# Expert layer: completion semaphores and throttle of the indirect DMAs that scatter token rows into expert slots, with the waits that depend on them

A Trainium2 kernel in raw Bass, reviewed for correctness before it was run.

## The reference

~~~python
import numpy as np
import jax
import jax.numpy as jnp
def _softmax(x, axis=-1):
    return jax.nn.softmax(x, axis=axis)
def _gelu(x):
    return jax.nn.gelu(x, approximate=True)
def _silu(x):
    return jax.nn.silu(x)
def _sigmoid(x):
    return jax.nn.sigmoid(x)
def _layernorm(x, axis=-1, eps=1e-05):
    m = jnp.mean(x, axis=axis, keepdims=True)
    v = jnp.var(x, axis=axis, keepdims=True)
    return (x - m) / jnp.sqrt(v + eps)
def _scatter_add(tgt, idx, src, axis=0):
    return tgt.at[idx].add(src)
def _segment_sum(src, seg, n):
    return jax.ops.segment_sum(src, seg, n)
kernel_name = 'mk_hybrid_d1_jaxref_r8_6d8276'
def setup_inputs(seed: int=0):
    np.random.seed(seed)
    _w = jnp.asarray
    def _L0_attn_a_setup():
        import jax, jax.numpy as jnp
        import numpy as np
        B, T, C = (8, 128, 256)
        def wkv(time_decay, time_first, k, v):
            w = -jnp.exp(time_decay)
            u = time_first
            b, t, c = k.shape
            k_t = jnp.transpose(k, (1, 0, 2))
            v_t = jnp.transpose(v, (1, 0, 2))
            def step(carry, kv):
                p, q, o = carry
                kt, vt = kv
                no = jnp.maximum(o, u + kt)
                A = jnp.exp(o - no)
                Bc = jnp.exp(u + kt - no)
                y = (A * p + Bc * vt) / (A * q + Bc)
                no2 = jnp.maximum(w + o, kt)
                A2 = jnp.exp(w + o - no2)
                B2 = jnp.exp(kt - no2)
                return ((A2 * p + B2 * vt, A2 * q + B2, no2), y)
            init = (jnp.zeros((b, c), k.dtype), jnp.zeros((b, c), k.dtype), jnp.full((b, c), -1e+38, k.dtype))
            _, y = jax.lax.scan(step, init, (k_t, v_t))
            return jnp.transpose(y, (1, 0, 2))
        key = jax.random.key(seed)
        k1, k2, k3, k4, k5 = jax.random.split(key, 5)
        x = jax.random.normal(k1, (B, T, C), dtype=jnp.float32)
        W_rvk = jax.random.normal(k2, (3 * C, C), dtype=jnp.float32) / np.sqrt(C).astype(np.float32)
        W_out = jax.random.normal(k3, (C, C), dtype=jnp.float32) / np.sqrt(C).astype(np.float32)
        time_decay = jax.random.normal(k4, (C,), dtype=jnp.float32) * 0.1
        time_first = jax.random.normal(k5, (C,), dtype=jnp.float32) * 0.1
        return {'x': x, 'W_rvk': W_rvk, 'W_out': W_out, 'time_decay': time_decay, 'time_first': time_first}
    _L0_attn_a_in = _L0_attn_a_setup()
    def _L0_attn_b_setup():
        import jax, jax.numpy as jnp
        import numpy as np
        B, S, HID, QK, H = (2, 256, 256, 256, 16)
        DK, DV = (QK // H, HID // H)
        EPS = 1e-05
        key = jax.random.key(seed)
        ks = jax.random.split(key, 8)
        sd = 1.0 / np.sqrt(HID)
        inp = {'x': jax.random.normal(ks[0], (B, S, HID), jnp.float32), 'wq': jax.random.normal(ks[1], (HID, QK), jnp.float32) * sd, 'bq': jnp.zeros((QK,), jnp.float32), 'wk': jax.random.normal(ks[2], (HID, QK), jnp.float32) * sd, 'bk': jnp.zeros((QK,), jnp.float32), 'wv': jax.random.normal(ks[3], (HID, HID), jnp.float32) * sd, 'bv': jnp.zeros((HID,), jnp.float32), 'wg': jax.random.normal(ks[4], (HID, HID), jnp.float32) * sd, 'bg': jnp.zeros((HID,), jnp.float32), 'wo': jax.random.normal(ks[5], (HID, HID), jnp.float32) * sd, 'bo': jnp.zeros((HID,), jnp.float32), 'gn_w': jnp.ones((HID,), jnp.float32), 'gn_b': jnp.zeros((HID,), jnp.float32), 'gamma': 1.0 - jnp.exp(jnp.linspace(-np.log(32.0), -np.log(512.0), H)).astype(jnp.float32)}
        return inp
    _L0_attn_b_in = _L0_attn_b_setup()
    def _L0_ffn_setup():
        import jax, jax.numpy as jnp
        import numpy as np
        B, T, D = (2, 128, 256)
        E, F, K = (64, 64, 4)
        S, HS = (2, 64 * 4)
        key = jax.random.key(seed)
        ks = jax.random.split(key, 9)
        s = 0.02
        f32 = jnp.float32
        return {'x': jax.random.normal(ks[0], (B, T, D), f32), 'router_w': jax.random.normal(ks[1], (D, E), f32) * s, 'router_bias': jnp.zeros((E,), f32), 'wg': jax.random.normal(ks[2], (E, D, F), f32) * s, 'wu': jax.random.normal(ks[3], (E, D, F), f32) * s, 'wd': jax.random.normal(ks[4], (E, F, D), f32) * s, 'swg': jax.random.normal(ks[5], (S, D, HS), f32) * s, 'swu': jax.random.normal(ks[6], (S, D, HS), f32) * s, 'swd': jax.random.normal(ks[7], (S, HS, D), f32) * s}
    _L0_ffn_in = _L0_ffn_setup()
    _d = {'L0_attn_a_x': _L0_attn_a_in['x'], 'L0_attn_a_W_rvk': _L0_attn_a_in['W_rvk'], 'L0_attn_a_W_out': _L0_attn_a_in['W_out'], 'L0_attn_a_time_decay': _L0_attn_a_in['time_decay'], 'L0_attn_a_time_first': _L0_attn_a_in['time_first'], 'L0_attn_b_wq': _L0_attn_b_in['wq'], 'L0_attn_b_bq': _L0_attn_b_in['bq'], 'L0_attn_b_wk': _L0_attn_b_in['wk'], 'L0_attn_b_bk': _L0_attn_b_in['bk'], 'L0_attn_b_wv': _L0_attn_b_in['wv'], 'L0_attn_b_bv': _L0_attn_b_in['bv'], 'L0_attn_b_wg': _L0_attn_b_in['wg'], 'L0_attn_b_bg': _L0_attn_b_in['bg'], 'L0_attn_b_wo': _L0_attn_b_in['wo'], 'L0_attn_b_bo': _L0_attn_b_in['bo'], 'L0_attn_b_gn_w': _L0_attn_b_in['gn_w'], 'L0_attn_b_gn_b': _L0_attn_b_in['gn_b'], 'L0_attn_b_gamma': _L0_attn_b_in['gamma'], 'L0_ffn_router_w': _L0_ffn_in['router_w'], 'L0_ffn_router_bias': _L0_ffn_in['router_bias'], 'L0_ffn_wg': _L0_ffn_in['wg'], 'L0_ffn_wu': _L0_ffn_in['wu'], 'L0_ffn_wd': _L0_ffn_in['wd'], 'L0_ffn_swg': _L0_ffn_in['swg'], 'L0_ffn_swu': _L0_ffn_in['swu'], 'L0_ffn_swd': _L0_ffn_in['swd']}
    _x0 = _d['L0_attn_a_x']
    _d['L0_attn_a_x'] = jax.random.normal(jax.random.fold_in(jax.random.key(seed), 1), (4, 1024, 256), dtype=_x0.dtype)
    del _x0
    return _d
def reference(L0_attn_a_x, L0_attn_a_W_rvk, L0_attn_a_W_out, L0_attn_a_time_decay, L0_attn_a_time_first, L0_attn_b_wq, L0_attn_b_bq, L0_attn_b_wk, L0_attn_b_bk, L0_attn_b_wv, L0_attn_b_bv, L0_attn_b_wg, L0_attn_b_bg, L0_attn_b_wo, L0_attn_b_bo, L0_attn_b_gn_w, L0_attn_b_gn_b, L0_attn_b_gamma, L0_ffn_router_w, L0_ffn_router_bias, L0_ffn_wg, L0_ffn_wu, L0_ffn_wd, L0_ffn_swg, L0_ffn_swu, L0_ffn_swd):
    def _L0_attn_a_ref(x, W_rvk, W_out, time_decay, time_first):
        import jax, jax.numpy as jnp
        import numpy as np
        B, T, C = (8, 128, 256)
        def wkv(time_decay, time_first, k, v):
            w = -jnp.exp(time_decay)
            u = time_first
            b, t, c = k.shape
            k_t = jnp.transpose(k, (1, 0, 2))
            v_t = jnp.transpose(v, (1, 0, 2))
            def step(carry, kv):
                p, q, o = carry
                kt, vt = kv
                no = jnp.maximum(o, u + kt)
                A = jnp.exp(o - no)
                Bc = jnp.exp(u + kt - no)
                y = (A * p + Bc * vt) / (A * q + Bc)
                no2 = jnp.maximum(w + o, kt)
                A2 = jnp.exp(w + o - no2)
                B2 = jnp.exp(kt - no2)
                return ((A2 * p + B2 * vt, A2 * q + B2, no2), y)
            init = (jnp.zeros((b, c), k.dtype), jnp.zeros((b, c), k.dtype), jnp.full((b, c), -1e+38, k.dtype))
            _, y = jax.lax.scan(step, init, (k_t, v_t))
            return jnp.transpose(y, (1, 0, 2))
        rvk = jnp.einsum('btc,dc->btd', x, W_rvk)
        r, v, k = jnp.split(rvk, 3, axis=-1)
        y = jax.nn.sigmoid(r) * wkv(time_decay, time_first, k, v)
        return jnp.einsum('btc,dc->btd', y, W_out)
    def _L0_attn_b_ref(x, wq, bq, wk, bk, wv, bv, wg, bg, wo, bo, gn_w, gn_b, gamma):
        import jax, jax.numpy as jnp
        import numpy as np
        B, S, HID, QK, H = (2, 256, 256, 256, 16)
        DK, DV = (QK // H, HID // H)
        EPS = 1e-05
        b, s, hid = x.shape
        h = gamma.shape[0]
        dk = wq.shape[1] // h
        dv = hid // h
        q = (x @ wq + bq).reshape(b, s, h, dk).transpose(0, 2, 1, 3)
        k = (x @ wk + bk).reshape(b, s, h, dk).transpose(0, 2, 1, 3)
        v = (x @ wv + bv).reshape(b, s, h, dv).transpose(0, 2, 1, 3)
        idx = jnp.arange(s)
        diff = idx[:, None] - idx[None, :]
        expn = jnp.maximum(diff, 0).astype(x.dtype)
        dmask = jnp.where(diff >= 0, gamma[:, None, None] ** expn, 0.0)
        scores = jnp.einsum('bhnd,bhmd->bhnm', q, k) * dmask
        ret = jnp.einsum('bhnm,bhmv->bhnv', scores, v)
        mean = ret.mean(axis=(2, 3), keepdims=True)
        var = ((ret - mean) ** 2).mean(axis=(2, 3), keepdims=True)
        norm = (ret - mean) * jax.lax.rsqrt(var + EPS)
        norm = norm * gn_w.reshape(h, dv)[None, :, None, :] + gn_b.reshape(h, dv)[None, :, None, :]
        ro = norm.transpose(0, 2, 1, 3).reshape(b, s, hid)
        gate = jax.nn.silu(x @ wg + bg)
        out = gate * ro @ wo + bo
        return out
    def _L0_ffn_ref(x, router_w, router_bias, wg, wu, wd, swg, swu, swd):
        import jax, jax.numpy as jnp
        import numpy as np
        B, T, D = (2, 128, 256)
        E, F, K = (64, 64, 4)
        S, HS = (2, 64 * 4)
        b, t, d = x.shape
        flat = x.reshape(b * t, d)
        n = flat.shape[0]
        logits = flat @ router_w
        scores = jax.nn.softmax(logits, axis=-1)
        _, topk_idx = jax.lax.top_k(logits + router_bias, K)
        topk_scores = jnp.take_along_axis(scores, topk_idx, axis=-1)
        topk_scores = topk_scores / topk_scores.sum(axis=-1, keepdims=True)
        comb = jnp.zeros((n, E), dtype=flat.dtype).at[jnp.arange(n)[:, None], topk_idx].set(topk_scores)
        g = jax.nn.silu(jnp.einsum('nd,edf->nef', flat, wg))
        u = jnp.einsum('nd,edf->nef', flat, wu)
        routed = jnp.einsum('ne,nef,efd->nd', comb, g * u, wd)
        sg = jax.nn.silu(jnp.einsum('nd,sdh->nsh', flat, swg))
        su = jnp.einsum('nd,sdh->nsh', flat, swu)
        shared = jnp.einsum('nsh,shd->nd', sg * su, swd)
        return (routed + shared).reshape(b, t, d)
    x = L0_attn_a_x
    x = x + _L0_attn_a_ref(_layernorm(x, axis=-1), L0_attn_a_W_rvk, L0_attn_a_W_out, L0_attn_a_time_decay, L0_attn_a_time_first)
    x = x + _L0_ffn_ref(_layernorm(x, axis=-1), L0_ffn_router_w, L0_ffn_router_bias, L0_ffn_wg, L0_ffn_wu, L0_ffn_wd, L0_ffn_swg, L0_ffn_swu, L0_ffn_swd)
    x = x + _L0_attn_b_ref(_layernorm(x, axis=-1), L0_attn_b_wq, L0_attn_b_bq, L0_attn_b_wk, L0_attn_b_bk, L0_attn_b_wv, L0_attn_b_bv, L0_attn_b_wg, L0_attn_b_bg, L0_attn_b_wo, L0_attn_b_bo, L0_attn_b_gn_w, L0_attn_b_gn_b, L0_attn_b_gamma)
    x = x + _L0_ffn_ref(_layernorm(x, axis=-1), L0_ffn_router_w, L0_ffn_router_bias, L0_ffn_wg, L0_ffn_wu, L0_ffn_wd, L0_ffn_swg, L0_ffn_swu, L0_ffn_swd)
    return x
_drawn_inputs = setup_inputs
def setup_inputs(seed=0):
    import zlib
    import numpy as np
    out = dict(_drawn_inputs(seed))
    spreads = {'L0_attn_b_bq': (0.0, 0.1),
     'L0_attn_b_bk': (0.0, 0.1),
     'L0_attn_b_bv': (0.0, 0.1),
     'L0_attn_b_bg': (0.0, 0.1),
     'L0_attn_b_bo': (0.0, 0.1),
     'L0_attn_b_gn_w': (1.0, 0.2),
     'L0_attn_b_gn_b': (0.0, 0.1),
     'L0_ffn_router_bias': (0.0, 0.8)}
    factors = {'L0_attn_a_time_decay': 2.845,
     'L0_attn_a_time_first': 3.613,
     'L0_ffn_router_w': 8.0,
     'L0_ffn_wg': 8.0,
     'L0_ffn_wu': 8.0,
     'L0_ffn_wd': 8.0}
    for name, (base, spread) in spreads.items():
        noise = np.random.default_rng([zlib.crc32(name.encode()), seed]).standard_normal(out[name].shape)
        drawn = base * np.exp(spread * noise) if base else spread * noise
        out[name] = jnp.asarray(drawn.astype(out[name].dtype))
    for name, factor in factors.items():
        out[name] = (out[name] * factor).astype(out[name].dtype)
    return out
~~~

## The kernel before

This version failed with a semaphore race:

~~~text
SemaphoreRace: Pool (I-6472) waits for semaphore $109 moe1_landed0 >= 16, which can be met by Pool (I-6460) (incremented it to 16) and also by Pool (I-6469) (incremented it to 64): on hardware the wait may pass after either.
~~~

Parts that the change does not touch are left out, as marked.

~~~python
from contextlib import ExitStack
import concourse.bass as bass
from concourse import mybir
P = 128
F32 = mybir.dt.float32
BF16 = mybir.dt.bfloat16
I32 = mybir.dt.int32
U32 = mybir.dt.uint32
ALU = mybir.AluOpType
ACT = mybir.ActivationFunctionType
AX_X = mybir.AxisListType.X
EPS = 1e-5
class Arena:
    def __init__(self, tensor, floats):
        self.tensor, self.floats, self.at = tensor, floats, 0
    def take(self, *shape, at=None):
        n = 1
        for s in shape:
            n *= s
        start = self.at if at is None else at
        assert start + n <= self.floats, (start, n, self.floats)
        if at is None:
# ... lines 23 to 31 left out
class Sems:
# ... lines 33 to 35 left out
    def __call__(self, name):
        if name not in self.known:
            self.known[name] = self.nc.alloc_semaphore(name=f"{self.phase}_{name}")
# ... lines 39 to 42 left out
class Chain:
    def __init__(self, engine, sem, per_turn=0, turn=0, before=0):
        self.engine, self.sem, self.n = engine, sem, 0
        self.base = per_turn * turn + before
    def step(self, instruction):
        self.n += 1
# ... lines 49 to 58 left out
def time_mix(nc, k, x, w_rvk, w_out, time_decay, time_first):
    B, T, C = x.shape
    TB = T // P
    CH = C // P
    N = 512
    BLK = N // P
    HALVES = B * T // N
    UNITS = HALVES * CH
    RING = 4
    R_MIN = 36.0
# ... lines 69 to 102 left out
    with ExitStack() as ctx:
        sem = Sems(nc, ctx, "mix")
        rkv = [[ctx.enter_context(nc.psum_tensor(f"mix_{g}{c}", [P, N], F32)) for g in "kvr"] for c in range(2)]
        banks = [ctx.enter_context(nc.psum_tensor(f"mix_{g}", [P, N], F32)) for g in ("tp", "op")]
        block = ctx.enter_context(nc.Block())
        def sums(engine, steps, n):
            b, h, c = place(n)
            i, before = n % RING, slice(h * N, (h + 1) * N)
            engine.wait_ge(sem("pq_ready"), n + 1)
            engine.wait_ge(sem("exp1"), n + 1)
            engine.tensor_tensor(num[:, i, :], wa[:, i, :], p[:, b % 2, c, before], ALU.mult)
            steps.step(engine.tensor_tensor(wa[:, i, :], wa[:, i, :], q[:, b % 2, c, before], ALU.mult))
            steps.step(engine.tensor_tensor(vs[:, i, :], wb[:, i, :], vs[:, i, :], ALU.mult))
            steps.settled()
# ... lines 117 to 261 left out
        def _(dve):
# ... lines 263 to 268 left out
            SETUP = 1 + 5 * CH
# ... lines 270 to 289 left out
            def differences(n):
                _, h, c = place(n)
                before, after = slice(h * N, (h + 1) * N), slice(h * N + 1, (h + 1) * N + 1)
                pk = rkv[n % 2][0]
                dve.wait_ge(sem("k_ready"), n + 1)
                steps.link(dve.tensor_tensor_scan(o[:, c, after], fall[:, c:c + 1].to_broadcast([P, N]), pk[:, :],
                                                  o[:, c, h * N:h * N + 1], ALU.add, ALU.max))
                dve.scalar_tensor_tensor(delta[:, n % RING, :], pk[:, :], decay[:, c:c + 1], o[:, c, before],
                                         ALU.add, ALU.subtract).then_inc(sem("k_free"), 1)
            def states(n):
# ... lines 300 to 340 left out
class Slots:
    TAIL = 8
    NOWHERE = 32768
    def __init__(self, nc, tokens, width, experts, choices):
# ... lines 345 to 347 left out
        self.x = [nc.dram_tensor(f"slots_x{turn}", (self.tiles * P, width + tail), F32, kind="Internal").ap()
                  for turn, tail in ((1, 0), (2, self.TAIL))]
        self.y = nc.dram_tensor("slots_y", (self.tiles * P, width), F32, kind="Internal").ap()
        self.y_of = nc.dram_tensor("pairs_y", (self.pairs, width), F32, kind="Internal").ap()
        self.expert = nc.dram_tensor("slots_expert", (self.tiles,), I32, kind="Internal").ap()
class Choices:
# ... lines 354 to 359 left out
    def gather(self, pool, t, under_way):
        self.free(pool, t)
        for i in range(self.K):
            before = self.K * (t - self.first) + i - under_way
            if before >= 0:
                turn, place = divmod(before // self.K, self.G)
                pool.wait_ge(self.sem(f"in{(self.first + place) % self.G}_{i % 2}"),
                             16 * (self.K // 2 * turn + before % self.K // 2 + 1))
            pool.indirect_dma_start(out=self.ring[:, t % self.G, i, :], in_=self.k.slots.y, out_offset=None,
                                    in_offset=bass.IndirectOffsetOnAxis(ap=self.k.slot[:, t, i:i + 1], axis=0))\
# ... lines 370 to 392 left out
def experts(nc, k, phase, turn, scatters, early, sum_tiles, router_w, router_bias, w_gu, w_d, sw_gu, sw_d, out=None):
    NT, D = k.res.shape[1], k.res.shape[2]
    E = router_w.shape[1]
    F = w_d.shape[1]
    K = 4
    KH = D // P
    BLK = 4
    N = BLK * P
    NB = NT // BLK
    SH = sw_d.shape[0] // P
    NX = k.slots.tiles
    slots = k.slots
    x_slots = slots.x[scatters]
    FB = early
    FFN_LATER = range(FB, NB)
    W = x_slots.shape[1]
    arena = k.arena
    arena.at = 0
    TRING, LRING, HRING = 4, 3, SH + 2
    xn = arena.take(NT, W)
    XN_END = arena.at
    sgu = arena.take(KH, 2 * SH * P)
    SGU_END = arena.at
# ... lines 416 to 425 left out
    wd = arena.take(E, D, at=0)
    arena.at = E * D
    wgu = arena.take(KH, E, 2 * F)
    slot, gate = k.slot, k.gate
    expert_row = arena.take(NX).bitcast(I32)
    at_experts = arena.at
    rstd = arena.take(NB, BLK)
    offset = arena.take(NB, BLK)
    if FFN_LATER:
        at_experts = arena.at
    count = arena.take(2, E)
    over = arena.take(E).bitcast(I32)
    rows = arena.take(2, E).bitcast(I32)
    fresh = arena.take(E)
    since = arena.take(E)
    shift = arena.take(E)
    place_of = arena.take(E)
    rows_of = arena.take(E)
    moved = arena.take(E)
    slot_f = arena.take(BLK * K)
    row = arena.take(BLK * K).bitcast(I32)
    within = arena.take(BLK * K).bitcast(I32)
    odd = arena.take(BLK * K).bitcast(I32)
    gate_max = arena.take(NT)
    gate_sum = arena.take(NT)
    tile_no = arena.take(2)
    tile_expert = arena.take(2)
    tile_expert_i = arena.take(2).bitcast(I32)
    sd = arena.take(SH, D)
    rw = arena.take(KH, E)
    bias = arena.take(BLK, E)
    stats = arena.take(BLK, 6)
    moments = arena.take(NB, BLK, 2)
    best = arena.take(BLK, 8)
    which = arena.take(BLK, 8).bitcast(U32)
    choices_of = arena.take(BLK, K)
    xnt += [arena.take(KH, N) for _ in range(TRING - 1)]
    sg = arena.take(2, N)
    sht = arena.take(HRING, N)
    assert arena.at <= k.ZERO_AT
    arena.at = at_experts
    XRING, XTRING, YRING, RING = (8, 2, 4, 8) if scatters else (5, 3, 4, 8)
    HTRING = 3 if scatters else 4
    xin = arena.take(XRING, 2, W)
    xt = arena.take(XTRING, 2 * KH * P)
    weights = arena.take(3, 2, KH, 2 * F)
    sig = arena.take(2, 2 * P)
    ht = arena.take(HTRING, 2 * P)
    wd_pair = arena.take(HTRING, D)
    ytile = arena.take(YRING, 2, D)
    if scatters:
        every_expert = arena.take(NX).bitcast(I32)
        hits = arena.take(4, K)
        target = arena.take(4)
        goes_to = every_expert
    elif out is None:
        assert arena.at <= k.ZERO_AT + 64
    G = 8
    if sum_tiles:
        arena.at = 0
        chosen_y = arena.take(G, K, D)
        late_sgu = arena.take(KH, 2 * SH * P)
        late_sd = arena.take(SH, D)
        late_xn = arena.take(max(len(FFN_LATER), 1), BLK, D)
        late_xnt = arena.take(2, KH * N).rearrange("p r (h n) -> p r h n", n=N)
        GRING, LATE_HRING = 3, 2 * SH
        late_sg = arena.take(GRING, N)
        late_sht = arena.take(LATE_HRING, N)
        assert arena.at <= E * D + 2 * KH * E * F
    AHEAD = 3
    LANDED = 16 * BLK * K
    UNDER_WAY = 4
    WD_LOADS = NB + 2
    assert 1 <= FB < NB - AHEAD + 2
    with ExitStack() as ctx:
        sem = Sems(nc, ctx, phase)
        wide = [ctx.enter_context(nc.psum_tensor(f"{phase}_wide{i}", [P, 2, N], F32)) for i in range(2)]
        narrow = [ctx.enter_context(nc.psum_tensor(f"{phase}_narrow{i}", [P, N], F32)) for i in range(4)]
        tp = narrow[0][:, :]
        down_ps = narrow[1][:, :].rearrange("p (j d) -> p j d", d=D)
        lg = narrow[2][:, 0:BLK * E].rearrange("p (j e) -> p j e", e=E)
        ranks = narrow[3][:, :].rearrange("p (j e) -> p j e", e=E)
        gate_ps = [wide[i][:, 0, :] for i in range(2)]
        up_ps = [wide[i][:, 1, :] for i in range(2)]
        def tp_of(n, h):
            return narrow[1][:, :] if n == 0 and h else tp
        handed = {"slots": sem("slots_handed"), "y": sem("y_handed")}
        def hand_over(engine, what):
            engine.sem_inc(handed[what], 1)
            engine.wait_ge(handed[what], 5)
        def route_sync(sp):
            sp.dma_start(rw, router_w.rearrange("(h p) n -> p h n", p=P)).then_inc(sem("rw"), 16)
            for j in range(BLK):
                sp.dma_start(bias[:, j, :], router_bias.rearrange("(o e) -> o e", o=1).to_broadcast([P, E]))\
                    .then_inc(sem("rw"), 16)
            sp.dma_start(sgu, sw_gu.rearrange("(h p) n -> p h n", p=P)).then_inc(sem("shared_w"), 16)
            sp.dma_start(sd, sw_d.rearrange("(j p) n -> p j n", p=P)).then_inc(sem("shared_w"), 16)
            sp.dma_start(wgu, w_gu.rearrange("(h p) e n -> p h e n", p=P)).then_inc(sem("wgu"), 16)
            def load_down(first, end):
                sp.dma_start(wd[0:F, first:end], w_d[first:end].rearrange("e f d -> f e d")).then_inc(k.wd_in, 16)
            assert XN_END % D == 0 and SGU_END % D == 0
            for n in range(NB):
                if n == NB - 2:
                    sp.wait_ge(sem("tile_expert"), 1)
                    sp.dma_start(slots.expert.rearrange("(p j) -> p j", j=2), tile_expert_i[0:NX // 2])\
                        .then_inc(sem("expert_out"), 16)
                    sp.wait_ge(sem("expert_out"), 16)
                    sp.dma_start(expert_row[0:1], slots.expert.rearrange("(o n) -> o n", o=1)).then_inc(sem("expert_in"), 16)
                if n == NB - 1:
                    sp.wait_ge(sem("gu_full"), SH * FB)
                    load_down(XN_END // D, SGU_END // D)
                    sp.wait_ge(sem("picks_done"), NB)
                    load_down(SGU_END // D, E)
                if n < NB - 1:
                    sp.wait_ge(sem(f"landed{n}"), LANDED)
                    load_down(BLK * n * W // D, BLK * (n + 1) * W // D)
            sp.wait_ge(sem("expert_in"), 16)
            sp.wait_ge(sem("wgu"), 16)
            hand_over(sp, "slots")
        def route_tensor(pe):
            def transposes(n, h):
                pe.wait_ge(sem("xn_done"), BLK * (n + 1))
                if n:
                    pe.wait_ge(sem("tp_read"), KH * n + h)
                for j in range(BLK):
                    last = pe.transpose(tp_of(n, h)[:, j * P:(j + 1) * P], xn[:, BLK * n + j, h * P:(h + 1) * P],
                                        k.ident[:, :])
                last.then_inc(sem("tp_full"), 1)
            def logits(n):
                pe.wait_ge(sem("tp_read"), KH * (n + 1))
                if n:
                    pe.wait_ge(sem("lg_copied"), n)
                for j in range(BLK):
                    for h in range(KH):
                        last = pe.matmul(lg[:, j, :], xnt[n % TRING][:, h, j * P:(j + 1) * P], rw[:, h, :],
                                         start=h == 0, stop=h == KH - 1)
                last.then_inc(sem("lg_full"), 1)
            def rank(n):
                pe.wait_ge(sem("chosen_ready"), n + 1)
                if n:
                    pe.wait_ge(sem("ranks_read"), n)
                pe.matmul(ranks[:, 0:BLK, :], k.tri_bf[:, :], chosen[:, :], start=True, stop=False, skip_group_check=True)
                for back in range(1, BLK):
                    pe.matmul(ranks[:, back:BLK, :], k.ones_bf[:, :], chosen[:, 0:(BLK - back) * E],
                              start=False, stop=back == BLK - 1, skip_group_check=True)
                for j in range(BLK):
                    last = pe.matmul(ranks[:, BLK, :], k.ones_bf[:, :], chosen[:, j * E:(j + 1) * E],
                                     start=j == 0, stop=j == BLK - 1, skip_group_check=True)
                last.then_inc(sem("ranked"), 1)
            def gate_up(n, j):
                q = SH * n + j
                pe.wait_ge(sem("tp_read"), KH * (n + 1))
                if q >= 2:
                    pe.wait_ge(sem("sht_ready"), q - 1)
                for bank, at in ((gate_ps[q % 2], j * P), (up_ps[q % 2], (SH + j) * P)):
                    for h in range(KH):
                        last = pe.matmul(bank[:, :], sgu[:, h, at:at + P], xnt[n % TRING][:, h, :],
                                         start=h == 0, stop=h == KH - 1)
                last.then_inc(sem("gu_full"), 1)
            def down(n, half):
                pe.wait_ge(sem("sht_ready"), SH * (n + 1))
                if n or half:
                    pe.wait_ge(sem("down_read"), 2 * n + half)
                for i in range(2):
                    at = (2 * half + i) * P
                    for m in range(SH):
                        last = pe.matmul(down_ps[:, i, :], sht[:, (SH * n + m) % HRING, at:at + P], sd[:, m, :],
                                         start=m == 0, stop=m == SH - 1)
                last.then_inc(sem("down_full"), 1)
            pe.wait_ge(k.const_ready, k.CONSTS)
            transposes(0, 0)
            transposes(0, 1)
            pe.wait_ge(sem("rw"), 16 * (1 + BLK))
            logits(0)
            transposes(1, 0)
            transposes(1, 1)
            rank(0)
            logits(1)
            transposes(2, 0)
            transposes(2, 1)
            pe.wait_ge(sem("shared_w"), 32)
            gate_up(0, 0)
            rank(1)
            logits(2)
            gate_up(0, 1)
# ... lines 611 to 655 left out
                q = SH * n + j
                act.wait_ge(sem("gu_full"), q + 1)
                if q >= 2:
                    act.wait_ge(sem("sht_ready"), q - 1)
                act.activation(sg[:, q % 2, :], gate_ps[q % 2][:, :], ACT.Silu).then_inc(sem("sg_ready"), 1)
            normalise(0, 2)
            keep_transposes(0, 0)
            keep_transposes(0, 1)
            normalise(1)
            keep_logits(0)
            keep_transposes(1, 0)
            keep_transposes(1, 1)
            normalise(2)
            keep_transposes(2, 0)
            keep_transposes(2, 1)
            keep_logits(1)
            silu(0, 0)
            normalise(3)
            keep_logits(2)
            silu(0, 1)
            for n in range(FB):
                a = n + AHEAD
                silu(n, 2)
                if a < NB:
                    keep_transposes(a, 0)
                silu(n, 3)
                if a < NB:
                    keep_transposes(a, 1)
                if n + 1 < FB:
                    silu(n + 1, 0)
                if a < NB:
                    keep_logits(a)
                if n + 1 < FB:
                    silu(n + 1, 1)
                if a + 1 < NB:
                    normalise(a + 1)
            act.preload_act_table(ACT.Exp)
            act.wait_ge(sem("gates_shifted"), 1)
            act.activation(gate, gate, ACT.Exp).then_inc(sem("gate_exps"), 1)
            act.wait_ge(sem("xn_done"), BLK * NB)
            act.wait_ge(sem("tp_read"), KH * NB)
            act.wait_ge(sem("lg_copied"), NB)
            act.wait_ge(sem("sg_ready"), SH * FB)
            act.wait_ge(sem("gate_exps"), 1)
            hand_over(act, "slots")
        def route_gpsimd(pool):
            pool.iota(tile_no[0:NX // 2], [[P, 2]], base=0, channel_multiplier=2 * P,
                      allow_small_or_imprecise_dtypes=True).then_inc(sem("tables"), 1)
            powers = Chain(pool, sem("power_steps"))
            def power(first, end):
                pool.wait_ge(sem("var_ready"), end)
                powers.link(pool.tensor_tensor(rstd[:, first:end], rstd[:, first:end],
                                               k.minus_half[:, 0:BLK * (end - first)].rearrange("p (n j) -> p n j", j=BLK),
                                               ALU.pow))
                pool.tensor_tensor(offset[:, first:end], offset[:, first:end], rstd[:, first:end], ALU.mult)\
                    .then_inc(sem("moments_ready"), end - first)
            if scatters:
                pool.iota(xn[:, :, D + K:D + 2 * K], [[K * P, NT], [1, K]], base=-slots.NOWHERE, channel_multiplier=K,
                          allow_small_or_imprecise_dtypes=True).then_inc(sem("tables"), 1)
            power(0, 1)
            power(1, 2)
            power(2, 5)
            pool.wait_ge(k.slots_zeroed, 16 * k.ZEROINGS * (1 + scatters))
            pool.wait_ge(sem("tables"), 2 if scatters else 1)
            for n in range(NB):
                pool.wait_ge(sem("xn_done"), BLK * (n + 1))
                pool.wait_ge(sem("slots_ready"), n + 1)
                for j in range(BLK):
                    t = BLK * n + j
                    for i in range(K):
                        before = K * t + i - UNDER_WAY
                        if before >= 0:
                            pool.wait_ge(sem(f"landed{before // (BLK * K)}"), 16 * (before % (BLK * K) + 1))
                        pool.indirect_dma_start(out=x_slots, in_=xn[:, t, :], in_offset=None,
                                                out_offset=bass.IndirectOffsetOnAxis(ap=slot[:, t, i:i + 1], axis=0))\
                            .then_inc(sem(f"landed{n}"), 16)
                if n == 1:
                    power(5, 8)
            pool.wait_ge(sem("moments_ready"), NB)
            hand_over(pool, "slots")
        def route_vector(dve):
            steps = Chain(dve, sem("steps"))
            def statistics(n):
                for j in range(BLK):
                    steps.step(dve.bn_stats(stats[:, j, :], k.res[:, BLK * n + j, :]))
                steps.settled()
                for j in range(BLK):
                    steps.step(dve.bn_aggr(moments[:, n, j], stats[:, j, :]))
                steps.settled()
                steps.step(dve.tensor_scalar(rstd[:, n], moments[:, n, :, 1], EPS, None, ALU.add))
                steps.link(dve.tensor_scalar(offset[:, n], moments[:, n, :, 0], -1.0, None, ALU.mult))
                dve.sem_inc(sem("var_ready"), 1)
            def normalise_first(first):
                dve.wait_ge(sem("moments_ready"), 1)
                for j in range(first, BLK):
                    dve.tensor_scalar(xn[:, j, 0:D], k.res[:, j, :], rstd[:, 0, j:j + 1], offset[:, 0, j:j + 1],
                                      ALU.mult, ALU.add).then_inc(sem("xn_done"), 1)
            def choose(n):
                hots = hot[n % LRING]
                by_choice = hots.rearrange("p (t i) e -> p t i e", i=K)
                sums = chosen.rearrange("p (t e) -> p t e", e=E)
                dve.wait_ge(sem("lg_full"), n + 1)
                steps.link(dve.tensor_tensor(biased, lg[:, :, :], bias, ALU.add))
                dve.sem_inc(sem("lg_biased"), 1)
                for j in range(BLK):
                    steps.step(dve.max(best[:, j, :], biased[:, j, :]))
                steps.settled()
                for j in range(BLK):
                    steps.step(dve.max_index(which[:, j, :], best[:, j, :], biased[:, j, :]))
                steps.settled()
                choice = xn[:, BLK * n:BLK * (n + 1), D:D + K] if scatters else choices_of
                steps.link(dve.tensor_copy(choice, which[:, :, 0:K]))
                steps.link(dve.tensor_tensor(by_choice,
                                             k.iota64[:, 0:E].unsqueeze(1).unsqueeze(1).to_broadcast([P, BLK, K, E]),
                                             choice.unsqueeze(3).to_broadcast([P, BLK, K, E]), ALU.is_equal))
                steps.link(dve.tensor_tensor(sums, by_choice[:, :, 0, :], by_choice[:, :, 1, :], ALU.add))
                for i in range(2, K):
                    steps.link(dve.tensor_tensor(sums, sums, by_choice[:, :, i, :], ALU.add))
                dve.sem_inc(sem("chosen_ready"), 1)
            def slots_of(n):
                now, old = n % 2, (n + 1) % 2
                dve.wait_ge(sem("ranked"), n + 1)
                over_tiles = [P, BLK, E]
                if n == 0:
                    steps.step(dve.tensor_copy(place, ranks[:, 0:BLK, :]))
                    steps.link(dve.tensor_copy(count[:, now], ranks[:, BLK, :]))
                else:
                    steps.step(dve.tensor_tensor(place, ranks[:, 0:BLK, :], place_of.unsqueeze(1).to_broadcast(over_tiles),
                                                 ALU.add))
                    steps.link(dve.tensor_tensor(count[:, now], ranks[:, BLK, :], count[:, old], ALU.add))
                dve.sem_inc(sem("ranks_read"), 1)
                steps.link(dve.tensor_scalar(over, count[:, now], float(P - 1), None, ALU.add))
                steps.link(dve.tensor_scalar(rows[:, now], over, -P, None, ALU.bitwise_and))
                if n == 0:
                    steps.link(dve.tensor_tensor_scan(ends[:, n], k.ones_f[:, 0:E], rows[:, now], 0.0, ALU.mult, ALU.add))
                    steps.link(dve.tensor_tensor(shift, ends[:, n], rows[:, now], ALU.subtract))
                    steps.link(dve.tensor_tensor(place, place, shift.unsqueeze(1).to_broadcast(over_tiles), ALU.add))
                else:
                    steps.link(dve.tensor_tensor(fresh, rows[:, now], rows[:, old], ALU.subtract))
                    steps.link(dve.tensor_tensor_scan(ends[:, n], k.ones_f[:, 0:E], fresh, ends[:, n - 1, E - 1:E],
                                                      ALU.mult, ALU.add))
                    steps.step(dve.tensor_tensor(newer, place, rows_of.unsqueeze(1).to_broadcast(over_tiles), ALU.is_ge))
                    steps.link(dve.tensor_tensor(since, ends[:, n], rows[:, now], ALU.subtract))
                    steps.link(dve.tensor_tensor(moved, since, shift, ALU.subtract))
                    steps.link(dve.tensor_tensor(newer, newer, moved.unsqueeze(1).to_broadcast(over_tiles), ALU.mult))
                    steps.link(dve.tensor_tensor(place, place, newer, ALU.add))
# ... lines 802 to 836 left out
            def name_pages():
                HALF = NX // 2
# ... lines 839 to 855 left out
            choose(1)
            slots_of(1)
            multiply(0, 0)
            choose(2)
            pick_gates(0)
            multiply(0, 1)
            slots_of(2)
            pick_gates(1)
            statistics(6)
            statistics(7)
            for n in range(FB):
                a = n + AHEAD
                if n:
                    add_down(n - 1, 1)
                multiply(n, 2)
                if a <= NB:
                    pick_gates(a - 1)
                multiply(n, 3)
                if n + 1 < FB:
                    multiply(n + 1, 0)
                if a < NB:
                    choose(a)
                add_down(n, 0)
                if n + 1 < FB:
                    multiply(n + 1, 1)
                if a < NB:
                    slots_of(a)
                if a == NB - 1:
                    name_pages()
            add_down(FB - 1, 1)
            steps.link(dve.tensor_reduce(gate_max, gate, AX_X, ALU.max))
            steps.link(dve.tensor_tensor(gate, gate, gate_max.unsqueeze(2).to_broadcast([P, NT, K]), ALU.subtract))
            dve.sem_inc(sem("gates_shifted"), 1)
            dve.wait_ge(sem("gate_exps"), 1)
            steps.link(dve.tensor_reduce(gate_sum, gate, AX_X, ALU.add))
            steps.link(dve.reciprocal(gate_sum, gate_sum))
            steps.link(dve.tensor_tensor(gate, gate, gate_sum.unsqueeze(2).to_broadcast([P, NT, K]), ALU.mult))
            dve.wait_ge(sem("sht_ready"), SH * FB)
            dve.wait_ge(sem("down_read"), 2 * FB)
            hand_over(dve, "slots")
        def exp_sem(name):
            return sem("exp_" + name)
        xt_ps, h_ps, y_ps = narrow[0:2], narrow[2:4], wide
        x_v = x_slots.rearrange("(s p t) d -> s p t d", p=P, t=2)
        y_v = slots.y.rearrange("(s p t) d -> s p t d", p=P, t=2)
        NP = NX // 2
        HIDDEN, DOWN = 2, 4
        Y_LANDED = 32 if scatters else 16
        assert NP % RING == 0
        def load_experts(engine, held, first):
            row = expert_row[0:1, 2 * first:2 * (first + RING)]
            _, values = nc.values_load_multi_w_load_instructions(
                row, engines=[engine], min_val=0, max_val=E - 1,
                skip_runtime_bounds_check_because="tile_expert is an index below 64 by its mask")
            for at in range(RING):
                held[first + at] = values[2 * at:2 * at + 2]
        def copy_weights(engine, expert, n, j):
            return engine.tensor_copy(weights[:, n % 3, j], wgu[:, :, bass.ds(expert, 1), :].rearrange("p h o n -> p h (o n)"))
        def down_of(expert):
            return wd[0:F, bass.ds(expert, 1), :].rearrange("p o n -> p (o n)")
        def experts_sync(sp):
            def load(n):
                if n >= XRING:
                    sp.wait_ge(exp_sem("xt_full"), n - XRING + 1)
                    if scatters:
                        sp.wait_ge(exp_sem("targets"), (n - XRING) // 2 + 1)
                sp.dma_start(xin[:, n % XRING], x_v[n]).then_inc(exp_sem(f"x_in{n % XRING}"), 16)
            def store(n):
                sp.wait_ge(exp_sem("y_kept"), n + 1)
                sp.dma_start(y_v[n], ytile[:, n % YRING]).then_inc(exp_sem(f"y_out{n % YRING}"), 16)
            sp.wait_ge(sem(f"landed{NB - 1}"), LANDED)
            load(0)
            load(1)
            if scatters:
                sp.dma_start(every_expert, slots.expert.rearrange("(o n) -> o n", o=1).to_broadcast([P, NX]))\
                    .then_inc(exp_sem("every_expert"), 16)
            for n in range(2, XRING):
                load(n)
            first, end = BLK * (NB - 1) * W // D, BLK * NB * W // D
            sp.dma_start(wd[0:F, first:end], w_d[first:end].rearrange("e f d -> f e d")).then_inc(k.wd_in, 16)
            if scatters:
                for n in range(XRING, NP):
                    load(n)
            else:
                for s in range(NP + DOWN):
                    if s + XRING < NP:
                        load(s + XRING)
                    if s >= DOWN:
                        store(s - DOWN)
            hand_over(sp, "y")
        def experts_tensor(pe):
            def transposes(n):
                pe.wait_ge(exp_sem(f"x_in{n % XRING}"), 16 * (n // XRING + 1))
                if n >= 2:
                    pe.wait_ge(exp_sem("xt_read"), n - 1)
                for j in range(2):
                    for h in range(KH):
                        last = pe.transpose(xt_ps[n % 2][:, (j * KH + h) * P:(j * KH + h + 1) * P],
                                            xin[:, n % XRING, j, h * P:(h + 1) * P], k.ident[:, :])
                last.then_inc(exp_sem("xt_full"), 1)
            def hidden(n):
                pe.wait_ge(exp_sem("weights_ready"), 2 * (n + 1))
                pe.wait_ge(exp_sem("xt_read"), n + 1)
                if n >= 2:
                    pe.wait_ge(exp_sem("ht_ready"), n - 1)
                for j in range(2):
                    for h in range(KH):
                        last = pe.matmul(h_ps[n % 2][:, j * P:(j + 1) * P], weights[:, n % 3, j, h, :],
                                         xt[:, n % XTRING, (j * KH + h) * P:(j * KH + h + 1) * P],
                                         start=h == 0, stop=h == KH - 1)
                last.then_inc(exp_sem("h_full"), 1)
            def down(n):
                pe.wait_ge(exp_sem("ht_ready"), n + 1)
                for j in range(2):
                    pe.wait_ge(exp_sem(f"wd_ready{j}"), n + 1)
                if n >= 2:
                    pe.wait_ge(exp_sem("y_kept"), n - 1)
                for j in range(2):
                    rows = slice(j * F, (j + 1) * F)
                    last = pe.matmul(y_ps[n % 2][:, j, 0:D], ht[rows, n % HTRING, j * P:(j + 1) * P],
                                     wd_pair[rows, n % HTRING, :], start=True, stop=True)
                last.then_inc(exp_sem("y_full"), 1)
            for s in range(NP + DOWN):
                if s < NP:
                    transposes(s)
                if HIDDEN <= s < NP + HIDDEN:
                    hidden(s - HIDDEN)
                if scatters:
                    if s >= DOWN:
                        down(s - DOWN)
                elif s > DOWN and (s - DOWN) % 2:
                    down(s - DOWN - 1)
                    down(s - DOWN)
            pe.wait_ge(exp_sem("xt_full"), NP)
            pe.wait_ge(exp_sem("h_full"), NP)
            pe.wait_ge(exp_sem("y_full"), NP)
            hand_over(pe, "y")
        def experts_scalar(act):
            act.preload_act_table(ACT.Silu)
            held = {}
            load_experts(mybir.EngineType.Activation, held, 0)
# ... lines 997 to 1125 left out
        PAIRS = BLK // 2
        LATE = len(FFN_LATER)
        SUMMED = sum_tiles // 2
# ... lines 1129 to 1233 left out
        def sum_gpsimd(pool):
            if not scatters:
                for place in range(YRING):
                    pool.wait_ge(exp_sem(f"y_out{place}"), Y_LANDED * NP // YRING)
                for t in range(sum_tiles):
                    choices.gather(pool, t, UNDER_WAY)
        def sum_vector(dve):
            def multiply(q):
# ... lines 1242 to 1307 left out
def retention(nc, k, w_qk, w_vg, w_o, b_q, b_k, b_vg, b_o, gn_w, gn_b, gamma, batches, zeroes):
    B = batches
    NT, D = k.res.shape[1], k.res.shape[2]
    TB = NT // B
    HEADS = gamma.shape[0]
    DH = D // HEADS
    CH = D // P
    HC = HEADS // CH
    GR = 4
    BLK = 4
    N = BLK * P
    T = TB * P
    H = TB // BLK
    COUNT = float(T * DH)
# ... lines 1322 to 1355 left out
    W = 3 * P + 1
# ... lines 1357 to 1367 left out
    G = TB
    chosen_y = arena.take(G, k.gate.shape[2], D)
    assert arena.at <= k.ZERO_AT
    powers_dram = nc.dram_tensor("gamma_powers", (HEADS, W), F32, kind="Internal").ap()
    with ExitStack() as ctx:
        sem = Sems(nc, ctx, "ret")
        choices = Choices(k, sem, chosen_y, k.gate.shape[2], first=TB)
        def bank(name):
            return ctx.enter_context(nc.psum_tensor(f"ret_{name}", [P, N], F32))
# ... lines 1377 to 1383 left out
        LOADS = 4
        TP_TURN = TB + H
# ... lines 1386 to 1389 left out
        UP_TURN = TB - 1
        PJ_T = 3 * CH
        PJ_USES = PJ_T + BLK // 2
# ... lines 1393 to 1398 left out
        RT_TURN = TB + 2 + TB // 2
        block = ctx.enter_context(nc.Block())
        @block.sync
        def _(sp):
# ... lines 1403 to 1432 left out
            PAIRS = NT // 2
# ... lines 1434 to 1891 left out
class Kept:
    CONSTS = 7
    def __init__(self, nc, ctx):
        def sb(name, shape, dt):
            return ctx.enter_context(nc.sbuf_tensor(name, shape, dt))
# ... lines 1897 to 1904 left out
        self.const_made = ctx.enter_context(nc.semaphore("const_made"))
        self.const_ready = ctx.enter_context(nc.semaphore("const_ready"))
# ... lines 1907 to 1910 left out
        self.wd_in = ctx.enter_context(nc.semaphore("wd_in"))
        self.slots_zeroed = ctx.enter_context(nc.semaphore("slots_zeroed"))
# ... lines 1913 to 1947 left out
def kernel(**inputs):
# ... lines 1949 to 1953 left out
    D = g[a + "x"].shape[-1]
# ... lines 1955 to 1981 left out
    aps = {n: nc.dram_tensor(n, v.shape, mybir.dt.from_np(v.dtype), kind="ExternalInput").ap()
           for n, v in arrays.items()}
    out = nc.dram_tensor("out", arrays["x"].shape, F32, kind="ExternalOutput").ap()
# ... lines 1985 to 1987 left out
~~~

## The change

The scatters of normalised rows into the expert slots stay throttled to four under way. Their completions now go round four semaphores instead of one per block of tokens, and each scatter first waits for the previous scatter on its own semaphore, so no semaphore ever has two in flight. The Sync engine waits on all four before it loads down-projection weights over a block's rows or reads the slots back. This is meant to remove the reported semaphore race while keeping the same overlap.

~~~diff
--- before.py
+++ after.py
@@ -492,10 +492,10 @@
         late_sg = arena.take(GRING, N)
         late_sht = arena.take(LATE_HRING, N)
         assert arena.at <= E * D + 2 * KH * E * F
     AHEAD = 3
-    LANDED = 16 * BLK * K
     UNDER_WAY = 4
+    LANDED = 16 * BLK * K // UNDER_WAY
     WD_LOADS = NB + 2
     assert 1 <= FB < NB - AHEAD + 2
     with ExitStack() as ctx:
         sem = Sems(nc, ctx, phase)
@@ -536,9 +536,10 @@
                     load_down(XN_END // D, SGU_END // D)
                     sp.wait_ge(sem("picks_done"), NB)
                     load_down(SGU_END // D, E)
                 if n < NB - 1:
-                    sp.wait_ge(sem(f"landed{n}"), LANDED)
+                    for nth in range(UNDER_WAY):
+                        sp.wait_ge(sem(f"landed{nth}"), LANDED * (n + 1))
                     load_down(BLK * n * W // D, BLK * (n + 1) * W // D)
             sp.wait_ge(sem("expert_in"), 16)
             sp.wait_ge(sem("wgu"), 16)
             hand_over(sp, "slots")
@@ -722,14 +723,14 @@
                 pool.wait_ge(sem("slots_ready"), n + 1)
                 for j in range(BLK):
                     t = BLK * n + j
                     for i in range(K):
-                        before = K * t + i - UNDER_WAY
-                        if before >= 0:
-                            pool.wait_ge(sem(f"landed{before // (BLK * K)}"), 16 * (before % (BLK * K) + 1))
+                        nth = K * t + i
+                        if nth >= UNDER_WAY:
+                            pool.wait_ge(sem(f"landed{nth % UNDER_WAY}"), 16 * (nth // UNDER_WAY))
                         pool.indirect_dma_start(out=x_slots, in_=xn[:, t, :], in_offset=None,
                                                 out_offset=bass.IndirectOffsetOnAxis(ap=slot[:, t, i:i + 1], axis=0))\
-                            .then_inc(sem(f"landed{n}"), 16)
+                            .then_inc(sem(f"landed{nth % UNDER_WAY}"), 16)
                 if n == 1:
                     power(5, 8)
             pool.wait_ge(sem("moments_ready"), NB)
             hand_over(pool, "slots")
@@ -922,9 +923,10 @@
                 sp.dma_start(xin[:, n % XRING], x_v[n]).then_inc(exp_sem(f"x_in{n % XRING}"), 16)
             def store(n):
                 sp.wait_ge(exp_sem("y_kept"), n + 1)
                 sp.dma_start(y_v[n], ytile[:, n % YRING]).then_inc(exp_sem(f"y_out{n % YRING}"), 16)
-            sp.wait_ge(sem(f"landed{NB - 1}"), LANDED)
+            for nth in range(UNDER_WAY):
+                sp.wait_ge(sem(f"landed{nth}"), LANDED * NB)
             load(0)
             load(1)
             if scatters:
                 sp.dma_start(every_expert, slots.expert.rearrange("(o n) -> o n", o=1).to_broadcast([P, NX]))\
~~~

## The check

The check is the build for the chip, then a run in the instruction-level simulator with its race detector on. The run must end, and the outputs must be finite and agree with the reference within bounds. The ways it can end:

A. it passes
B. a data race: two accesses to the same memory (SBUF, PSUM or DRAM) that nothing orders, a PSUM bank conflict among them
C. a semaphore race: a wait that different increments can meet, or an increment or clear that is not ordered with a wait and can change what the wait sees
D. deadlock or hang: instructions wait on each other for ever, whether the build finds the cycle, the simulator stops, or the run times out
E. NaN or inf turns up in an output or on the way
F. wrong values: finite, but they differ from the reference by more than the check allows
G. a read of memory that was never written or still holds another tile's data, or an access out of bounds
H. the build refuses the kernel: no space, an operand or instruction that the hardware rules do not allow, or a check of the builder such as low-precision accumulation
I. the chip stops the program with an error

## The review, before the run

**Scatter throttle on Pool.** The number `nth = K * t + i` runs from 0 to 127, with NT = 32, K = 4 and NB = 8. Scatter `nth` increments `landed{nth % UNDER_WAY}`. From the fifth on, Pool first waits for `16 * (nth // UNDER_WAY)`. Scatter 4 waits for `landed0 >= 16`, which only scatter 0 can supply. Scatter 8 waits for 32, after scatter 4. Each semaphore has at most one DMA in flight, so the reported race is closed.

**Sync waits.** `LANDED` is now 16·4·4/4 = 64. Block n ends after 4(n+1) scatters on each semaphore, so `LANDED * (n + 1)` is exact. The final wait is 64·8 = 512 on each semaphore, and 32 scatters × 16 = 512. A later increment to 80 is issued only after Pool has seen 64, so it cannot be mistaken for the one that meets Sync's wait.

**Memory behind these waits.** `wd` lies over `xn` at arena offset 0. `load_down(BLK * n * W // D, ...)` follows waits on all four semaphores, so every scatter that reads those rows has finished. The reload of `x_slots` through `x_v` also follows all four final waits. Both are safe.

**Deadlock.** Pool waits only for scatters it has already issued. Sync's additional waits have the same meaning as the old one, so no new cycle appears. The change needs fewer semaphores: four instead of eight per phase.

**Shapes, dtypes, numerics.** None of these change. The scatter operands and slot indices are the same.

**The gather that shares the throttle constant.** `sum_gpsimd` calls `choices.gather(pool, t, UNDER_WAY)` with `UNDER_WAY = 4`. The wait in `Choices.gather` names `in{...}_{i % 2}` and computes `16 * (self.K // 2 * turn + before % self.K // 2 + 1)`. That arithmetic means two semaphores per tile, with two of the four choices on each. The `then_inc` line is not shown, but only this assignment fits the count.

With four under way, `before = 4 * (t - first) + i - 4`, which is choice i of tile t−1. Worked out from tile 0:

- Tile 0 issues choices 0, 1, 2 and 3 with no throttle wait, since `before < 0`.
- Choices 0 and 2 both increment `in0_0`; choices 1 and 3 both increment `in0_1`.
- Tile 1, choice 0, waits for `in0_0 >= 16`. Choice 0 of tile 0 can supply that, and so can choice 2, because both are in flight.
- Tile 1, choice 1, has the same fault on `in0_1`.

Parity would suffice with two under way, because choice 2 would then wait for choice 0. With four, nothing orders them. Issue from one Pool queue does not help: the earlier error rejected scatters from that same queue. The Trainium skill's DMA page, "DMA: Bandwidth & Descriptors", says that two DMAs in flight on one semaphore can fill each other's counts, and asks for one semaphore per in-flight slot.

The path is very likely live in `moe1`. That phase uses the layout without a tail, so `scatters` is false. Retention builds its `Choices` with `first=TB`, which suggests `moe1` gathers the first eight tiles. The hidden `self.free(pool, t)` probably guards reuse of the ring, and that would not order two gathers of tile 0. The old run stopped at the fifth scatter, before any gather, so it gives no evidence that the gather is clean.

The consumer that waits for both gathers of a semaphore would be sound, since the full count needs both. Only the intermediate throttle wait is ambiguous.

**Least trust:** the wait in `Choices.gather` when it is called with four under way.

Chances: A 0.07, B 0.02, C 0.86, D 0.01, E 0.005, F 0.02, G 0.005, H 0.01, I 0.00.

Forecast: C

## The result

The version failed with a semaphore race.

~~~text
SemaphoreRace: Pool (I-10015) waits for semaphore $166 moe1_sum_in0_0 >= 16, which can be met by Pool (I-10003) (incremented it to 16) and also by Pool (I-10009) (incremented it to 32): on hardware the wait may pass after either.
~~~

## The repair

A later version passed the same check. Against the failing version:

~~~diff
--- before.py
+++ after.py
@@ -1232,19 +1232,19 @@
                     silu(SH * (m + 1) + 2)
                     silu(SH * (m + 1) + 3)
                 if m + 2 < LATE:
                     keep_transposes(m + 2, 1)
         def sum_gpsimd(pool):
             if not scatters:
                 for place in range(YRING):
                     pool.wait_ge(exp_sem(f"y_out{place}"), Y_LANDED * NP // YRING)
                 for t in range(sum_tiles):
-                    choices.gather(pool, t, UNDER_WAY)
+                    choices.gather(pool, t, 2)
         def sum_vector(dve):
             def multiply(q):
                 dve.wait_ge(sum_sem("sg_ready"), q + 1)
                 if q >= LATE_HRING:
                     dve.wait_ge(sum_sem("down_full"), 2 * ((q - LATE_HRING) // SH + 1))
                 dve.tensor_tensor(late_sht[:, q % LATE_HRING, :], late_sg[:, q % GRING, :], late_up_ps[q % GRING][:, :], ALU.mult)\
                     .then_inc(sum_sem("sht_ready"), 1)
             def add_choices(pair):
                 if pair >= PAIRS * FB:
~~~

## Why

**The fault.** The gather that sums the experts' results keeps four DMAs under way on semaphores that, within one tile, are told apart only by the parity of the choice. The call is `choices.gather(pool, t, UNDER_WAY)`, with `UNDER_WAY = 4`. The wait in `Choices.gather` names `in{(self.first + place) % self.G}_{i % 2}`. Its target is `16 * (self.K // 2 * turn + before % self.K // 2 + 1)`, which allows two increments of 16 per tile and parity.

**The arithmetic.** The loop of `sum_gpsimd` starts at tile 0, so take `first` as 0. With K = 4, `before = 4 * t + i - 4`.

- Tile 0: `before` is −4 to −1, so all four gathers are issued without this wait. Choices 0 and 2 go to `in0_0`, choices 1 and 3 to `in0_1`.
- Tile 1, choice 0: `before` is 0, so Pool waits for `in0_0 >= 16`.

Nothing has ordered choice 2 of tile 0 after choice 0 by then. Either can bring the semaphore to the value that the wait accepts.

The message says this: `moe1_sum_in0_0 >= 16`, met by one instruction "(incremented it to 16)" and by another "(incremented it to 32)". By the count above these are choices 0 and 2 of tile 0, and the waiter is choice 0 of tile 1. Choice 1 of tile 1 has the same flaw on `in0_1`. Choices 2 and 3 of tile 1 wait for 32, which needs both increments, so those waits are unambiguous.

**Relation to the change.** The gather call, its wait and `UNDER_WAY = 4` were already in the earlier version. That run was reported at `moe1_landed0`, a scatter wait, so it told nothing about the gathers. The change cured the scatters: `nth % UNDER_WAY` gives each of the four in flight its own semaphore. The next report lies in the sum, and the later version passes with those lines unchanged. The scatter lines and the Sync waits therefore have nothing to do with this failure.

**The repair.** One line changes: `choices.gather(pool, t, 2)`. Now `before = 4 * t + i - 2`.

- Tile 0, choice 2: `before` is 0, so it waits for `in0_0 >= 16` before it is issued. Only choice 0 can have supplied that.
- Tile 0, choice 3: the same on `in0_1` against choice 1.
- Tile 1, choice 0: `before` is 2, so it waits for `in0_0 >= 32`, which choice 2 completes.
- Tile 1, choice 2: `before` is 4, so it waits for `in1_0 >= 16`.

At most one gather per parity is in flight, so none of these throttle waits has two possible sources. This is a cure and not a way round the checker: the number under way now equals the number of semaphores that each tile's gathers go round. The price is two gathers in flight where there were four.

Keeping four under way with one semaphore per choice, as the scatters do, would be the alternative (not run). It would also need the wait in `Choices.gather` and presumably the hidden consumer waits adjusted.

**Not settled.** The `then_inc` line of the gather, `self.free` and the consumers of the gathered rows are left out above. The message fits the parity assignment, but the line itself is not visible. The bound that the retention phase passes to its own gathers is not shown either. The cost of the narrower throttle in time is not shown.

## On a chip

The ambiguity is real on a chip: the Trainium skill's page "DMA: Bandwidth & Descriptors" says that two DMAs in flight on one semaphore can fill each other's counts, so a count of 16 need not mean that the first gather has landed. In the lines shown this wait only paces the issue of later gathers, so an early pass would let one start too soon without itself reading unfinished data. Wrong data or a hang from it is not shown.

## The review in hindsight

The review was right about the letter, the place and the waiting trip. The deciding step was to carry `UNDER_WAY` beyond the edited lines to its other user and compare two numbers there: four in flight against two semaphores per tile. It then ran the formula from tile 0 and found that "Tile 1, choice 0, waits for `in0_0 >= 16`", which is the semaphore and value in the message.

Two further steps kept it from being talked out of this. It noted that the old run "stopped at the fifth scatter, before any gather, so it gives no evidence that the gather is clean". It also separated the final consumer's wait, which needs the full count, from the intermediate throttle wait.

The left-out increment line was inferred from the wait's own arithmetic, and the review said so. Its verdict on the edited scatter lines also held: the later version passes with them as they are.

## What to carry to other kernels

When a throttle lets N DMAs run at once, count the semaphores that their completions go round: unless every wait takes the full count of the DMAs that share a semaphore, each in-flight DMA needs its own, or an intermediate wait can be met by the wrong one. After mending such a race in one loop, check every other loop that uses the same limit with a different numbering of semaphores. A run that stops at the first race says nothing about the waits that come after it.
